# A change to a kernel

A Trainium2 kernel in Tile. Each change is traced through the code before it is run; then its result is given, and at the end why.

## The inputs

From the reference program:

~~~python
kernel_name = 'mk_xattn_ffn_d2_seqx_r8_87b434'
~~~

The reference program's inputs, by name, type and shape:

~~~text
x: float32 [32, 64, 512]
ctx_4096: float32 [32, 64, 512]
L0_xattn_Wq: float32 [512, 4096]
L0_xattn_bq: float32 [4096]
L0_xattn_Wkv: float32 [512, 2048]
L0_xattn_bkv: float32 [2048]
L0_xattn_Wo: float32 [4096, 512]
L0_xattn_bo: float32 [512]
L0_ffn_gate_w: float32 [512, 8]
L0_ffn_up_w: float32 [512, 1024]
L0_ffn_down_w: float32 [1024, 512]
L0_ffn_fc1_w: float32 [512, 256]
L0_ffn_fc2_w: float32 [256, 512]
L0_ffn_expert_w: float32 [256, 256]
L0_ffn_ln_gamma: float32 [512]
L0_ffn_ln_beta: float32 [512]
L1_xattn_wq: float32 [512, 512]
L1_xattn_wk: float32 [128, 512]
L1_xattn_wv: float32 [128, 512]
L1_xattn_wo: float32 [512, 512]
L1_xattn_ln_w: float32 [512]
L1_ffn_W_gate: float32 [512, 8]
L1_ffn_b_gate: float32 [8]
L1_ffn_W_e: float32 [8, 512, 512]
L1_ffn_b_e: float32 [8, 512]
~~~

## The kernel

This version passes the check below. Parts that the changes do not touch are left out, as marked.

~~~python
import math
from contextlib import ExitStack
import concourse.bass as bass
import concourse.tile as tile
from concourse import mybir
from concourse.masks import make_identity
from concourse._compat import with_exitstack
F32 = mybir.dt.float32
I32 = mybir.dt.int32
AF = mybir.ActivationFunctionType
ALU = mybir.AluOpType
AX = mybir.AxisListType
PSUM = bass.MemoryType.PSUM
P = 128
T = 2048
HID = 512
KT = HID // P
CH = 512
NC = T // CH
TT = CH // P
NG = 8
NE = 8
EPS = 1e-5
@with_exitstack
def layers(ctx: ExitStack, tc: tile.TileContext, a: dict, out: bass.AP):
    nc = tc.nc
    const = ctx.enter_context(tc.tile_pool(name="const", bufs=1))
    xpool = ctx.enter_context(tc.tile_pool(name="xres", bufs=1))
    work = ctx.enter_context(tc.tile_pool(name="work", bufs=2))
    small = ctx.enter_context(tc.tile_pool(name="small", bufs=4))
    psum = ctx.enter_context(tc.tile_pool(name="psum", bufs=2, space=PSUM))
    dram = ctx.enter_context(tc.tile_pool(name="dram", bufs=1, space=bass.MemoryType.DRAM))
    arena = xpool.tile([P, NE, KT, HID], F32, tag="arena", name="arena")
    def t8(name):
        return work.tile([P, 4, 512], F32, tag="t8", name=name, bufs=4)
    def t4(name):
        return work.tile([P, 2, 512], F32, tag="t4", name=name, bufs=3)
    def t2(name):
        return work.tile([P, 512], F32, tag="t2", name=name, bufs=7)
    def ps_mm(name):
        return psum.tile([P, 512], F32, tag="mm", name=name, bufs=4)
    def ps_sc(name):
        return psum.tile([P, 512], F32, tag="sc", name=name, bufs=2)
    def ps_tr(name):
        return psum.tile([P, 512], F32, tag="tr", name=name, bufs=2)
# ... lines 46 to 54 stand in the diff
    def rows(ap):
        return ap.rearrange("(k p) n -> p k n", p=P)
    def part(w, at, k, n):
        return w[:, at : at + k * n].rearrange("p (k n) -> p k n", k=k)
    def load_attn0(g):
        w = weights[:, g % 2]
        wq, wk = part(w, 0, KT, 512), part(w, 2048, KT, P)
        wv, wo = part(w, 2560, KT, P), part(w, 3072, 4, HID)
        nc.sync.dma_start(wk, rows(a["Wkv"][:, g * P : (g + 1) * P]))
        nc.sync.dma_start(wq, rows(a["Wq"][:, g * 512 : (g + 1) * 512]))
        nc.sync.dma_start(wv, rows(a["Wkv"][:, (NG + g) * P : (NG + g + 1) * P]))
        nc.sync.dma_start(wo, rows(a["Wo"][g * 512 : (g + 1) * 512, :]))
        return wq, wk, wv, wo
    def load_up():
        w = weights[:, 0]
        up, latent = part(w, 0, KT, 1024), part(w, 4096, KT, 256)
        nc.sync.dma_start(up, rows(a["up_w"]))
        return up, latent
    def fold_latent(dst):
        fc1 = t4("fc1").rearrange("p a (b n) -> p (a b) n", n=256)
        nc.sync.dma_start(fc1, rows(a["fc1_w"]))
        fc1T = t4("fc1T")
        for l in range(2):
            pt = ps_tr(f"pt_fc1_{l}")
# ... lines 79 to 84 left out
        nc.sync.dma_start(expert_w, rows(a["expert_w"]))
        for m in range(KT):
# ... lines 87 to 91 left out
            nc.scalar.copy(dst[:, m, :], pf[:, 0:256])
    def load_down():
        w = weights[:, 1]
        down, fc2 = part(w, 0, 8, HID), part(w, 4096, 2, HID)
        nc.sync.dma_start(down, rows(a["down_w"]))
        nc.sync.dma_start(fc2, rows(a["fc2_w"]))
        return down, fc2
    def load_attn1():
# ... lines 100 to 105 left out
        nc.sync.dma_start(wk, rows(a["wk1"]))
        nc.sync.dma_start(wv, rows(a["wv1"]))
        nc.sync.dma_start(wq, rows(a["wq1"]))
        nc.sync.dma_start(wo, rows(a["wo1"]))
        return wq, wk, wv, wo, kT, vb
    def load_experts():
        for e in range(NE):
            nc.sync.dma_start(arena[:, e], rows(a["W_e"][e]))
    xs, ctxT = [], []
    for c in range(NC):
        for t in range(TT):
# ... lines 117 to 119 left out
            xs.append(x)
        if c == 0:
            w_next = load_attn0(0)
        ct = arena[:, NC + c]
        nc.sync.dma_start(ct, rows(a["ctxT"][:, c * CH : (c + 1) * CH]))
        ctxT.append(ct)
# ... lines 126 to 133 left out
    bo = constant("bo", [P, HID], a["bo"].broadcast_to([P, HID]))
    gate0 = constant("gate0", [P, KT, NE], rows(a["gate_w"]))
    ln_w = constant("ln_w", [P, KT], a["ln_wT"])
    gate1 = constant("gate1", [P, KT, NE], rows(a["W_gate"]))
    b_gate = constant("b_gate", [P, NE], a["b_gate"].broadcast_to([P, NE]))
    head_mask = const.tile([P, NG], F32, tag="head_mask", name="head_mask")
    nc.gpsimd.memset(head_mask, 1.0)
    nc.gpsimd.affine_select(
        out=head_mask, in_=head_mask, compare_op=ALU.is_ge, fill=0.0,
        base=0, pattern=[[-16, NG]], channel_multiplier=1,
    )
    nc.gpsimd.affine_select(
        out=head_mask, in_=head_mask, compare_op=ALU.is_ge, fill=0.0,
        base=15, pattern=[[16, NG]], channel_multiplier=-1,
    )
    half_mask = const.tile([P, 2], F32, tag="half_mask", name="half_mask")
    nc.gpsimd.memset(half_mask, 0.0)
    nc.gpsimd.memset(half_mask[0:64, 0:1], 1.0)
    nc.gpsimd.memset(half_mask[64:128, 1:2], 1.0)
    earlier = const.tile([P, NE, NE], F32, tag="earlier", name="earlier")
    nc.gpsimd.memset(earlier, 1.0)
    nc.gpsimd.affine_select(
        out=earlier, in_=earlier, compare_op=ALU.is_gt, fill=0.0,
        base=0, pattern=[[1, NE], [-1, NE]], channel_multiplier=0,
    )
    before = const.tile([P, P], F32, tag="before", name="before")
    nc.gpsimd.memset(before, 1.0)
    nc.gpsimd.affine_select(
        out=before, in_=before, compare_op=ALU.is_gt, fill=0.0,
        base=0, pattern=[[1, P]], channel_multiplier=-1,
    )
    ones = const.tile([P, P], F32, tag="ones", name="ones")
    nc.gpsimd.memset(ones, 1.0)
    steps = const.tile([P, 64], F32, tag="steps", name="steps")
    nc.gpsimd.iota(
        steps, pattern=[[1, 64]], base=0, channel_multiplier=0,
        allow_small_or_imprecise_dtypes=True,
    )
    GROUPS = [range(0, NC - 1), range(NC - 1, NC)]
    CAP = [len(cs) * CH for cs in GROUPS]
    NB = [2 * cap // P + NE - 1 for cap in CAP]
    xg = [dram.tile([NE * cap, HID], F32, name=f"xg{i}") for i, cap in enumerate(CAP)]
    yg = [dram.tile([nb * P, HID], F32, name=f"yg{i}") for i, nb in enumerate(NB)]
    start_row = const.tile([P, 2, NE], F32, tag="start_row", name="start_row")
    for i, cap in enumerate(CAP):
        nc.gpsimd.iota(
            start_row[:, i, :], pattern=[[cap, NE]], base=0, channel_multiplier=0,
            allow_small_or_imprecise_dtypes=True,
        )
    zero = const.tile([P, P], F32, tag="zero", name="zero")
    nc.gpsimd.memset(zero, 0.0)
    def clear_lists(e):
        for i, cap in enumerate(CAP):
            nc.sync.dma_start(
                xg[i][e * cap : (e + 1) * cap, :].rearrange("(p m) (k n) -> p (m k) n", p=P, n=P),
# ... lines 189 to 212 stand in the diff
        mv, rstd = row_stats(tiles, name)
        if res is None:
            res = t8(f"fT_{name}")
        for t, x in enumerate(tiles):
            h = t2(f"h_{name}_{t}")
            nc.vector.tensor_scalar(
                h, x, mv[:, t, 0:1], rstd[:, t : t + 1], ALU.subtract, ALU.mult
            )
            pt = ps_tr(f"pt_{name}_{t}").rearrange("p (k n) -> p k n", k=KT)
            for k in range(KT):
# ... lines 223 to 229 stand in the diff
        nc.vector.tensor_reduce(mx, p3, AX.X, ALU.max)
        nc.vector.tensor_tensor(d3, p3, mx[:, :, None].broadcast_to([P, 8, 64]), ALU.subtract)
        nc.scalar.activation(dst, dst, AF.Exp, scale=scale)
        sm = small.tile([P, 8], F32, tag="sm", name=f"sm_{name}")
# ... lines 234 to 240 stand in the diff
    def q_pair(qT, p, b):
        return qT.rearrange("p a (b n) -> p (a b) n", n=P)[:, p * 8 + b, :]
    def add_to_x(i, ps):
        nc.vector.tensor_tensor(xs[i], ps, xs[i], ALU.add)
    hT = []
    def attn0_in(c):
        hT.append(normalized_T(c, f"a{c}", res=arena[:, c]))
        for t in range(TT):
            x = xs[c * TT + t]
            nc.gpsimd.tensor_tensor(x, x, bo, ALU.add)
    def attn0_keys(g, c, w):
        n = f"a{g}_{c}"
        pk = ps_mm(f"pk_{n}")
        accumulate_next(pk, [(w[1][:, k, :], ctxT[c][:, k, :]) for k in range(KT)])
        kT = t2(f"kT_{n}")
        nc.scalar.activation(kT, pk, AF.Identity, bias=bkv[:, g : g + 1])
        return kT
    def attn0_queries(g, c, w):
        n = f"a{g}_{c}"
        qT = t8(f"qT_{n}")
        for h in range(4):
            pq = ps_mm(f"pq_{n}_{h}")
            accumulate_next(
                pq, [(w[0][:, k, h * P : (h + 1) * P], hT[c][:, k, :]) for k in range(KT)]
            )
            nc.scalar.activation(
                q_heads(qT, h), pq.rearrange("p (b q) -> p b q", q=64),
                AF.Identity, bias=bq[:, 4 * g + h : 4 * g + h + 1],
            )
        return qT
    def attn0_values(g, c, w):
        n = f"a{g}_{c}"
        pv = ps_mm(f"pv_{n}")
        for t in range(TT):
            s = slice(t * P, (t + 1) * P)
            accumulate_next(pv[:, s], [(ctxT[c][:, k, s], w[2][:, k, :]) for k in range(KT)])
        v = t2(f"v_{n}")
        nc.vector.tensor_copy(v, pv)
        return v
    def attn0_scores(g, c, kT, qT):
        n = f"a{g}_{c}"
        at = t4(f"at_{n}")
        for p in range(2):
            sc = ps_sc(f"sc_{n}_{p}")
            for b in range(8):
                s = slice(b * 64, (b + 1) * 64)
                accumulate_next(sc[:, s], [(q_pair(qT, p, b), kT[:, s])])
            softmax(at[:, p, :], sc, 1.0 / math.sqrt(128), f"{n}_{p}")
        return at
    def attn0_turn(g, c, at):
        n = f"o{g}_{c}"
        atT = work.tile([P, TT, 2, P], F32, tag="t4", name=f"atT_{n}", bufs=3)
# ... lines 293 to 299 stand in the diff
        return atT
    def attn0_mix(g, c, v, atT):
        n = f"o{g}_{c}"
        oT = t8(f"oT_{n}")
        o5 = oT.rearrange("p h (t r q) -> p h t r q", t=TT, r=2)
        for u in range(2):
            po = [ps_mm(f"po_{n}_{u}_{r}") for r in range(2)]
            for i in range(2):
                t = 2 * u + i
                for r in range(2):
                    rr = slice(64 * r, 64 * r + 64)
                    accumulate_next(
                        po[r][:, i * 256 : (i + 1) * 256],
                        [(v[rr, t * P : (t + 1) * P], atT[rr, t, :, :])],
                    )
            for r in range(2):
                p4 = po[r].rearrange("p (t h q) -> p t h q", t=2, h=4)
                for i in range(2):
                    nc.vector.tensor_scalar(
                        o5[:, :, 2 * u + i, r, :], p4[:, i, :, :],
                        bkv[:, NG + g : NG + g + 1], None, ALU.add,
                    )
        return oT
    def attn0_out(g, c, w, oT):
        for t in range(TT):
            pp = ps_mm(f"pp_o{g}_{c}_{t}")
            accumulate_next(
# ... lines 327 to 330 left out
    last = None
    for i in range(NG * NC + 1):
        if i < NG * NC:
            g, c = divmod(i, NC)
            if c == 0:
                w = w_next
        if last is not None:
            gl, cl, wl, vl, atl = last
            atT = attn0_turn(gl, cl, atl)
        if i < NG * NC:
            kT = attn0_keys(g, c, w)
        if last is not None:
            oT = attn0_mix(gl, cl, vl, atT)
        if i < NG * NC:
            qT = attn0_queries(g, c, w)
            if g == 0 and c + 1 < NC:
                attn0_in(c + 1)
            v = attn0_values(g, c, w)
            at = attn0_scores(g, c, kT, qT)
        else:
            gamma, beta = arena[:, 0, 1, :], arena[:, 0, 2, :]
            nc.sync.dma_start(gamma, a["gamma"].broadcast_to([P, HID]))
            nc.sync.dma_start(beta, a["beta"].broadcast_to([P, HID]))
            up, latent = load_up()
            fold_latent(latent)
        if last is not None:
            attn0_out(gl, cl, wl, oT)
        if i < NG * NC:
            last = (g, c, w, v, at)
            if c == 0 and g + 1 < NG:
# ... lines 361 to 364 left out
    def ffn_in(c):
        n = f"f{c}"
        fT = normalized_T(c, n)
        lg = ps_tr(f"lg_{n}")
        for t in range(TT):
            accumulate(
                lg[:, t * NE : (t + 1) * NE],
                [(fT[:, k, t * P : (t + 1) * P], gate0[:, k, :]) for k in range(KT)],
            )
        logits = small.tile([P, TT, NE], F32, tag="lg", name=f"lgs_{n}")
        nc.vector.tensor_copy(
            logits, lg[:, : TT * NE].rearrange("p (t e) -> p t e", t=TT)
        )
        top = small.tile([P, TT, NE], F32, tag="top", name=f"top_{n}")
        for t in range(TT):
            nc.vector.max(top[:, t, :], logits[:, t, :])
        rw = small.tile([P, TT], F32, tag="rw", name=f"rw_{n}")
        nc.vector.tensor_tensor(rw, top[:, :, 0], top[:, :, 1], ALU.add)
        return fT, rw
    def ffn_up(c, fT):
        n = f"f{c}"
        hs = [t8(f"hs_{n}_{i}") for i in range(2)]
        for i in range(8):
# ... lines 388 to 393 left out
            nc.gpsimd.tensor_tensor(hs[i // 4][:, i % 4, :], r, r, ALU.mult)
# ... lines 395 to 402 left out
    def ffn_down(c, rw, hs, eo):
        n = f"f{c}"
        s8 = t8(f"s_{n}")
        for t in range(TT):
            s = slice(t * P, (t + 1) * P)
            pr = ps_sc(f"pr_{n}_{t}")
            accumulate(pr, [(eo[:, l, s], fc2[:, l, :]) for l in range(2)])
            rt = t2(f"rt_{n}_{t}")
            nc.scalar.activation(rt, pr, AF.Copy, scale=rw[:, t : t + 1])
            pd = ps_mm(f"pd_{n}_{t}")
            accumulate(pd, [(hs[i // 4][:, i % 4, s], down[:, i, :]) for i in range(8)])
            nc.vector.tensor_tensor(s8[:, t, :], pd, rt, ALU.add)
        mv, rstd = row_stats([s8[:, t, :] for t in range(TT)], f"{n}o")
        for t in range(TT):
            y = s8[:, t, :]
            nc.vector.tensor_scalar(
                y, y, mv[:, t, 0:1], rstd[:, t : t + 1], ALU.subtract, ALU.mult
            )
            nc.gpsimd.tensor_tensor(y, y, gamma, ALU.mult)
            nc.gpsimd.tensor_tensor(y, y, beta, ALU.add)
            x = xs[c * TT + t]
            nc.gpsimd.tensor_tensor(x, x, y, ALU.add)
    ready = ffn_in(0)
    for c in range(NC):
        fT, rw = ready
# ... lines 428 to 433 stand in the diff
        n = f"k{c}"
        pk = ps_mm(f"pk_{n}")
        accumulate_next(pk, [(wk1[:, k, :], ctxT[c][:, k, :]) for k in range(KT)])
        nc.scalar.copy(kT1[c], pk)
        for u in range(2):
            pv = ps_mm(f"pv_{n}_{u}")
            for i in range(4):
                b = 4 * u + i
                for r in range(2):
                    accumulate_next(
                        pv[64 * r : 64 * r + 64, i * P : (i + 1) * P],
                        [
                            (ctxT[c][:, k, b * 64 : (b + 1) * 64], wv1[:, k, :])
                            for k in range(KT)
# ... lines 448 to 497 stand in the diff
        atT = t4(f"atT_{n}").rearrange("p a (b n) -> p (a b) n", n=P)
        atT = atT.rearrange("p (i r) n -> p i r n", r=2)
# ... lines 500 to 506 stand in the diff
        return atT
# ... lines 508 to 514 stand in the diff
                    atT[:, i, :, :],
                    start=True,
                    stop=True,
                    tile_position=(0, 32 * i),
                )
            )
        nc.scalar.copy(
            oT[:, :, (b % 2) * 64 : (b % 2) * 64 + 64],
            po[:, :256].rearrange("p (j q) -> p j q", j=4),
        )
    def attn1_out(c, t, oT):
        pp = ps_mm(f"pp_{c}_{t}")
        accumulate_next(pp, [(oT[:, j, :], wo1[:, j, :]) for j in range(4)])
        add_to_x(c * TT + t, pp)
    def attn1_queries(c, rT, qT, heads):
        for j in heads:
            pq = ps_mm(f"pq_b{c}_{j}")
            accumulate_next(
                pq, [(wq1[:, k, j * P : (j + 1) * P], rT[:, k, :]) for k in range(KT)]
            )
            nc.scalar.copy(q_heads(qT, j), pq.rearrange("p (b q) -> p b q", q=64))
    counts, slots = {}, {}
    def route_logits(c, fT):
        n = f"e{c}"
        lg = ps_tr(f"lg_{n}")
        for t in range(TT):
            accumulate_next(
                lg[:, t * NE : (t + 1) * NE],
# ... lines 543 to 567 stand in the diff
        i = 0 if c in GROUPS[0] else 1
        cnt = ps_tr(f"cnt_{n}")
        k2 = keep.rearrange("p t e -> p (t e)")
# ... lines 571 to 587 stand in the diff
        i = 0 if c in GROUPS[0] else 1
        for t in tiles:
            for r in range(2):
                nc.gpsimd.indirect_dma_start(
                    out=xg[i],
                    out_offset=bass.IndirectOffsetOnAxis(ap=at[:, r, t : t + 1], axis=0),
                    in_=h[:, t, :],
                    in_offset=None,
# ... lines 596 to 654 stand in the diff
            v = nc.values_load(
                bi[0:1, 1, j : j + 1], engines=[mybir.EngineType.SP],
                min_val=0, max_val=NE * CAP[i] - P,
                skip_runtime_bounds_check_because="an expert's list and a block within it",
            )
            nc.sync.dma_start(xr[:, j - j0, :], xg[i][bass.ds(v, P), :])
        return xr
# ... lines 662 to 668 stand in the diff
        nc.scalar.copy(xT, pt)
        return xT
    def block_expert(i, j, xT, bi):
        n = f"{i}_{j}"
        v = [
            nc.values_load(
                bi[0:1, 0, j : j + 1], engines=[e], min_val=0, max_val=NE - 1,
                skip_runtime_bounds_check_because="a count of lists, cut at NE - 1",
            )
            for e in (mybir.EngineType.PE, mybir.EngineType.DVE)
        ]
        py = ps_mm(f"py_{n}")
        flat = arena.rearrange("p e k n -> p (e k) n")
        accumulate_next(
# ... lines 683 to 689 stand in the diff
        for r in range(2):
            nc.gpsimd.indirect_dma_start(
                out=ys[:, r, :],
                out_offset=None,
                in_=yg[i],
                in_offset=bass.IndirectOffsetOnAxis(ap=at[u][:, r, t : t + 1], axis=0),
# ... lines 696 to 751 stand in the diff
    qT = prep["qT"]
    for i in range(NI + 2):
        c, b = divmod(i, 8)
        if i + 1 < NI:
            kb[i + 1] = attn1_mask(*divmod(i + 1, 8))
        if i < NI:
            if b == 0:
                qT = prep["qT"]
            ats[i] = attn1_scores(c, b, qT, kb.pop(i))
        if 0 < i <= NI:
            atT = attn1_turn(*divmod(i - 1, 8), ats.pop(i - 1))
        if i > 1 and i % 2 == 1:
# ... lines 764 to 815 stand in the diff
    x, ctx_4096, L0_xattn_Wq, L0_xattn_bq, L0_xattn_Wkv, L0_xattn_bkv, L0_xattn_Wo,
    L0_xattn_bo, L0_ffn_gate_w, L0_ffn_up_w, L0_ffn_down_w, L0_ffn_fc1_w, L0_ffn_fc2_w,
    L0_ffn_expert_w, L0_ffn_ln_gamma, L0_ffn_ln_beta, L1_xattn_wq, L1_xattn_wk, L1_xattn_wv,
    L1_xattn_wo, L1_xattn_ln_w, L1_ffn_W_gate, L1_ffn_b_gate, L1_ffn_W_e, L1_ffn_b_e,
):
    import numpy as np
    import concourse.bacc as bacc
    from concourse.bass_utils import run_bass_kernel_spmd
    laid = {
        "x": x.reshape(T, HID),
        "ctxT": ctx_4096.reshape(T, HID).T,
        "Wq": L0_xattn_Wq,
        "bqT": L0_xattn_bq.reshape(32, P).T,
        "Wkv": L0_xattn_Wkv,
        "bkvT": L0_xattn_bkv.reshape(16, P).T,
        "Wo": L0_xattn_Wo,
        "bo": L0_xattn_bo.reshape(1, HID),
        "gate_w": L0_ffn_gate_w,
        "up_w": L0_ffn_up_w,
        "down_w": L0_ffn_down_w,
        "fc1_w": L0_ffn_fc1_w,
        "fc2_w": L0_ffn_fc2_w,
        "expert_w": L0_ffn_expert_w,
        "gamma": L0_ffn_ln_gamma.reshape(1, HID),
        "beta": L0_ffn_ln_beta.reshape(1, HID),
        "wq1": L1_xattn_wq.reshape(NG, 4, 16, HID).transpose(3, 1, 0, 2).reshape(HID, HID),
        "wk1": L1_xattn_wk.T,
        "wv1": L1_xattn_wv.T,
        "wo1": L1_xattn_wo.reshape(HID, NG, 4, 16).transpose(2, 1, 3, 0).reshape(HID, HID),
        "ln_wT": L1_xattn_ln_w.reshape(KT, P).T,
        "W_gate": L1_ffn_W_gate,
        "b_gate": L1_ffn_b_gate.reshape(1, NE),
# ... lines 848 to 863 left out
~~~

## The check

Each version is built for the chip and then run in the instruction-level simulator with its race detector on. The run must end, and the outputs must be finite and agree with the reference within bounds. A version can fail by a data race, a semaphore race, a deadlock, NaN or inf, wrong values, a read of memory that it has not written, or a refusal by the build. The simulator fills memory that was never written with NaN and refuses most reads of bytes that still belong to an earlier tile. Tile gives a tile its slot at its first write; tiles of one tag take their slots in the order in which the code first writes them, while other ready work may be reordered; a deadlock over slots is found when the kernel is built. The race detector takes semaphore waits and drains, with what follows from them, as order. Queue order serves between TensorE's matmuls and transposes, except in the row-tile case below; on another engine it does not order a compute instruction's write after an earlier compute instruction's read, whatever the distance. It also counts as data races, when nothing orders them, two engines on one PSUM bank and 32-partition quadrant, reads included; two matmuls from different row tiles of one tiling mode into one bank and quadrant; and two Pool instructions in which different Q7 cores both read or both write the same 16 partitions, the cores being counted from each operand's start partition. A wait on an engine's compute instruction covers its earlier compute instructions. Most reads of SBUF or PSUM bytes last written under another tensor's name are refused, padding included.

## Change 1, to the kernel above

~~~diff
--- before.py
+++ after.py
@@ -46,9 +46,11 @@
     def accumulate(ps, pairs):
         for i, (lhsT, rhs) in enumerate(pairs):
             nc.tensor.matmul(ps, lhsT, rhs, start=(i == 0), stop=(i == len(pairs) - 1))
+    def pin(ins):
+        return tc.keep_in_program_order(ins)
     def accumulate_next(ps, pairs):
         for i, (lhsT, rhs) in enumerate(pairs):
-            tc.keep_in_program_order(
+            pin(
                 nc.tensor.matmul(ps, lhsT, rhs, start=(i == 0), stop=(i == len(pairs) - 1))
             )
     weights = xpool.tile([P, 2, 5120], F32, tag="weights", name="weights")
@@ -189,24 +191,31 @@
                 zero[:, None, :].broadcast_to([P, cap // P * KT, P]),
             )
     def inv_sqrt(v, name):
-        s = small.tile([P, TT], F32, tag="sqrt", name=f"sq_{name}")
-        nc.scalar.activation(s, v, AF.Sqrt)
         y = small.tile([P, TT], F32, tag="rsqrt", name=f"rs_{name}")
-        nc.vector.reciprocal(y, s)
+        nc.vector.tensor_scalar(
+            y.bitcast(I32), v.bitcast(I32), -0.5, float(0x5F3759DF), ALU.mult, ALU.add
+        )
+        half = small.tile([P, TT], F32, tag="half", name=f"hf_{name}")
+        nc.vector.tensor_scalar(half, v, -0.5, None, ALU.mult)
         u = small.tile([P, TT], F32, tag="newton", name=f"nw_{name}")
-        nc.vector.tensor_tensor(u, v, y, ALU.mult)
-        nc.vector.tensor_tensor(u, u, y, ALU.mult)
-        nc.vector.tensor_scalar(u, u, -0.5, 1.5, ALU.mult, ALU.add)
-        nc.vector.tensor_tensor(y, y, u, ALU.mult)
+        for _ in range(4):
+            nc.vector.tensor_tensor(u, y, y, ALU.mult)
+            nc.vector.tensor_tensor(u, u, half, ALU.mult)
+            nc.vector.scalar_tensor_tensor(y, u, 1.5, y, ALU.add, ALU.mult)
         return y
-    def row_stats(tiles, name):
+    def row_stats(tiles, name, rms=False):
         mv = small.tile([P, TT, 2], F32, tag="mv", name=f"mv_{name}")
         for t, x in enumerate(tiles):
             st = small.tile([P, 6], F32, tag="bnst", name=f"st_{name}_{t}")
             nc.vector.bn_stats(st, x)
             nc.vector.bn_aggr(mv[:, t, :], st)
         v = small.tile([P, TT], F32, tag="var", name=f"v_{name}")
-        nc.vector.tensor_scalar(v, mv[:, :, 1], EPS, None, ALU.add)
+        if rms:
+            nc.vector.tensor_scalar(
+                v, mv[:, :, 1], 1.0 + EPS, EPS * EPS, ALU.mult, ALU.add
+            )
+        else:
+            nc.vector.tensor_scalar(v, mv[:, :, 1], EPS, None, ALU.add)
         return mv, inv_sqrt(v, name)
     def normalized_T(c, name, res=None):
         tiles = xs[c * TT : (c + 1) * TT]
@@ -223,7 +232,7 @@
                 nc.tensor.transpose(pt[:, k, :], h[:, k * P : (k + 1) * P], ident)
             nc.scalar.copy(res[:, :, t * P : (t + 1) * P], pt)
         return res
-    def softmax(dst, ps, scale, name, last=nc.vector):
+    def softmax(dst, ps, scale, name):
         d3 = dst.rearrange("p (g m) -> p g m", g=8)
         p3 = ps.rearrange("p (g m) -> p g m", g=8)
         mx = small.tile([P, 8], F32, tag="mx", name=f"mx_{name}")
@@ -234,7 +243,9 @@
         nc.vector.tensor_reduce(sm, d3, AX.X, ALU.add)
         rs = small.tile([P, 8], F32, tag="rs", name=f"rs_{name}")
         nc.vector.reciprocal(rs, sm)
-        last.tensor_tensor(d3, d3, rs[:, :, None].broadcast_to([P, 8, 64]), ALU.mult)
+        nc.vector.tensor_tensor(d3, d3, rs[:, :, None].broadcast_to([P, 8, 64]), ALU.mult)
+    def chunk_stats(c, name, rms=False):
+        return row_stats(xs[c * TT : (c + 1) * TT], name, rms)
     def q_heads(qT, h):
         v = qT.rearrange("p a (b n) -> p (a b) n", n=P)
         return v[:, (h // 2) * 8 : (h // 2) * 8 + 8, (h % 2) * 64 : (h % 2) * 64 + 64]
@@ -293,7 +304,7 @@
         for p in range(2):
             pt = ps_tr(f"pt_{n}_{p}").rearrange("p (t n) -> p t n", t=TT)
             for t in range(TT):
-                tc.keep_in_program_order(
+                pin(
                     nc.tensor.transpose(pt[:, t, :], at[:, p, t * P : (t + 1) * P], ident)
                 )
             nc.scalar.copy(atT[:, :, p, :], pt)
@@ -428,6 +439,8 @@
         hs, eo = ffn_up(c, fT)
         if c + 1 < NC:
             ready = ffn_in(c + 1)
+        else:
+            stats_b0 = chunk_stats(0, "b0", rms=True)
         ffn_down(c, rw, hs, eo)
     wq1, wk1, wv1, wo1, kT1, vb1 = load_attn1()
     def attn1_keys(c):
@@ -448,50 +461,61 @@
                         ],
                     )
             b = 4 * u
-            nc.vector.tensor_tensor(
-                vb1[c][:, b : b + 4, :].rearrange("p b (g h d) -> p (b g) h d", h=2, d=16),
-                pv.rearrange("p (b h d) -> p b h d", h=2, d=16),
-                half_mask[:, None, :, None].broadcast_to([P, 16, 2, 16]),
-                ALU.mult,
-            )
-    def chunk_stats(c, name, rms=False):
-        mv, rstd = row_stats(xs[c * TT : (c + 1) * TT], name)
-        if rms:
-            ms = small.tile([P, TT], F32, tag="ms", name=f"ms_{name}")
-            nc.vector.tensor_tensor(ms, mv[:, :, 1], rstd, ALU.mult)
-            nc.vector.tensor_tensor(ms, ms, rstd, ALU.mult)
-            nc.vector.tensor_scalar(ms, ms, EPS, None, ALU.add)
-            r = inv_sqrt(ms, f"{name}r")
-            nc.vector.tensor_tensor(rstd, rstd, r, ALU.mult)
-        return mv, rstd
+            pin(
+                nc.vector.tensor_tensor(
+                    vb1[c][:, b : b + 4, :].rearrange("p b (g h d) -> p (b g) h d", h=2, d=16),
+                    pv.rearrange("p (b h d) -> p b h d", h=2, d=16),
+                    half_mask[:, None, :, None].broadcast_to([P, 16, 2, 16]),
+                    ALU.mult,
+                )
+            )
     def norm_row(c, t, stats, h):
         mv, rstd = stats
-        nc.vector.tensor_scalar(
-            h, xs[c * TT + t], mv[:, t, 0:1], rstd[:, t : t + 1], ALU.subtract, ALU.mult
+        pin(
+            nc.vector.tensor_scalar(
+                h, xs[c * TT + t], mv[:, t, 0:1], rstd[:, t : t + 1], ALU.subtract, ALU.mult
+            )
         )
     def turn_row(t, h, res, name):
         pt = ps_tr(f"pt_{name}_{t}").rearrange("p (k n) -> p k n", k=KT)
         for k in range(KT):
-            tc.keep_in_program_order(
+            pin(
                 nc.tensor.transpose(pt[:, k, :], h[:, k * P : (k + 1) * P], ident)
             )
         nc.scalar.copy(res[:, :, t * P : (t + 1) * P], pt)
     def attn1_mask(c, b):
         kb = t2(f"kb_{c}_{b}")
-        nc.gpsimd.tensor_tensor(
-            kb.rearrange("p (g m) -> p g m", g=NG),
-            kT1[c][:, None, b * 64 : (b + 1) * 64].broadcast_to([P, NG, 64]),
-            head_mask[:, :, None].broadcast_to([P, NG, 64]),
-            ALU.mult,
+        pin(
+            nc.gpsimd.tensor_tensor(
+                kb.rearrange("p (g m) -> p g m", g=NG),
+                kT1[c][:, None, b * 64 : (b + 1) * 64].broadcast_to([P, NG, 64]),
+                head_mask[:, :, None].broadcast_to([P, NG, 64]),
+                ALU.mult,
+            )
         )
         return kb
     def attn1_scores(c, b, qT, kb):
         n = f"b{c}_{b}"
         at = t4(f"at_{n}")
+        sc = [ps_sc(f"sc_{n}_{p}") for p in range(2)]
+        d3 = [at[:, p, :].rearrange("p (g m) -> p g m", g=NG) for p in range(2)]
+        rs = [None, None]
         for p in range(2):
-            sc = ps_sc(f"sc_{n}_{p}")
-            accumulate_next(sc, [(q_pair(qT, p, b), kb)])
-            softmax(at[:, p, :], sc, 0.25, f"{n}_{p}", nc.gpsimd)
+            accumulate_next(sc[p], [(q_pair(qT, p, b), kb)])
+        for p in range(2):
+            p3 = sc[p].rearrange("p (g m) -> p g m", g=NG)
+            mx = small.tile([P, NG], F32, tag="mx", name=f"mx_{n}_{p}")
+            pin(nc.vector.tensor_reduce(mx, p3, AX.X, ALU.max))
+            mx = mx[:, :, None].broadcast_to([P, NG, 64])
+            pin(nc.vector.tensor_tensor(d3[p], p3, mx, ALU.subtract))
+            nc.scalar.activation(at[:, p, :], at[:, p, :], AF.Exp, scale=0.25)
+        for p in range(2):
+            sm = small.tile([P, NG], F32, tag="sm", name=f"sm_{n}_{p}")
+            pin(nc.vector.tensor_reduce(sm, d3[p], AX.X, ALU.add))
+            rs = small.tile([P, NG], F32, tag="rs", name=f"rs_{n}_{p}")
+            pin(nc.vector.reciprocal(rs, sm))
+            rs = rs[:, :, None].broadcast_to([P, NG, 64])
+            pin(nc.gpsimd.tensor_tensor(d3[p], d3[p], rs, ALU.mult))
         return at
     def attn1_turn(c, b, at):
         n = f"v{c}_{b}"
@@ -500,7 +524,7 @@
         for p in range(2):
             pt = ps_tr(f"pt_{n}_{p}").rearrange("p (t n) -> p t n", t=4)
             for i in range(4):
-                tc.keep_in_program_order(
+                pin(
                     nc.tensor.transpose(pt[:, i, :], at[:, p, i * P : (i + 1) * P], ident)
                 )
             nc.scalar.copy(atT[:, :, p, :], pt)
@@ -508,7 +532,7 @@
     def attn1_mix(c, b, atT, oT):
         po = ps_mm(f"po_{c}_{b}")
         for i in range(4):
-            tc.keep_in_program_order(
+            pin(
                 nc.tensor.matmul(
                     po[32 * i : 32 * i + 32, :256],
                     vb1[c][:, b, 32 * i : 32 * i + 32],
@@ -543,25 +567,27 @@
                 [(fT[:, k, t * P : (t + 1) * P], gate1[:, k, :]) for k in range(KT)],
             )
         logits = small.tile([P, TT, NE], F32, tag="lg", name=f"lgs_{n}")
-        nc.vector.tensor_tensor(
-            logits,
-            lg[:, : TT * NE].rearrange("p (t e) -> p t e", t=TT),
-            b_gate[:, None, :].broadcast_to([P, TT, NE]),
-            ALU.add,
+        pin(
+            nc.vector.tensor_tensor(
+                logits,
+                lg[:, : TT * NE].rearrange("p (t e) -> p t e", t=TT),
+                b_gate[:, None, :].broadcast_to([P, TT, NE]),
+                ALU.add,
+            )
         )
         rank = small.tile([P, TT, NE], F32, tag="rank", name=f"rank_{n}", bufs=2)
         for t in range(TT):
             other = logits[:, t, None, :].broadcast_to([P, NE, NE])
             own = logits[:, t, :, None].broadcast_to([P, NE, NE])
             same = small.tile([P, NE, NE], F32, tag="same", name=f"same_{n}_{t}", bufs=2)
-            nc.vector.tensor_tensor(same, other, own, ALU.is_equal)
-            nc.vector.tensor_tensor(same, same, earlier, ALU.mult)
+            pin(nc.vector.tensor_tensor(same, other, own, ALU.is_equal))
+            pin(nc.vector.tensor_tensor(same, same, earlier, ALU.mult))
             over = small.tile([P, NE, NE], F32, tag="over", name=f"over_{n}_{t}", bufs=2)
-            nc.vector.tensor_tensor(over, other, own, ALU.is_gt)
-            nc.vector.tensor_tensor(over, over, same, ALU.add)
-            nc.vector.tensor_reduce(rank[:, t, :], over, AX.X, ALU.add)
+            pin(nc.vector.tensor_tensor(over, other, own, ALU.is_gt))
+            pin(nc.vector.tensor_tensor(over, over, same, ALU.add))
+            pin(nc.vector.tensor_reduce(rank[:, t, :], over, AX.X, ALU.add))
         keep = small.tile([P, TT, NE], F32, tag="keep", name=f"keep_{n}")
-        nc.vector.tensor_scalar(keep, rank, 1.5, None, ALU.is_lt)
+        pin(nc.vector.tensor_scalar(keep, rank, 1.5, None, ALU.is_lt))
         return keep
     def route_places(c, keep):
         n = f"e{c}"
@@ -571,17 +597,17 @@
         accumulate_next(cnt[:, 0:32], [(before, k2)])
         accumulate_next(cnt[:, 32:64], [(ones, k2)])
         tot = small.tile([P, 2, TT, NE], F32, tag="tot", name=f"tot_{n}", bufs=2)
-        nc.vector.tensor_copy(tot, cnt[:, 0:64].rearrange("p (i t e) -> p i t e", i=2, t=TT))
+        pin(nc.vector.tensor_copy(tot, cnt[:, 0:64].rearrange("p (i t e) -> p i t e", i=2, t=TT)))
         run = small.tile([P, TT + 1, NE], F32, tag="run", name=f"run_{n}", bufs=2)
         if i in counts:
-            nc.vector.tensor_copy(run[:, 0, :], counts[i])
+            pin(nc.vector.tensor_copy(run[:, 0, :], counts[i]))
         else:
-            nc.vector.memset(run[:, 0, :], 0.0)
-        for t in range(TT):
-            nc.vector.tensor_tensor(run[:, t + 1, :], run[:, t, :], tot[:, 1, t, :], ALU.add)
+            pin(nc.vector.memset(run[:, 0, :], 0.0))
+        for t in range(TT):
+            pin(nc.vector.tensor_tensor(run[:, t + 1, :], run[:, t, :], tot[:, 1, t, :], ALU.add))
         counts[i] = run[:, TT, :]
         pos = small.tile([P, TT, NE], F32, tag="pos", name=f"pos_{n}")
-        nc.vector.tensor_tensor(pos, tot[:, 0], run[:, 0:TT, :], ALU.add)
+        pin(nc.vector.tensor_tensor(pos, tot[:, 0], run[:, 0:TT, :], ALU.add))
         slots[c] = (pos, keep)
         return chosen(pos, keep, start_row[:, i, :], n)
     def route_rows(c, h, at, tiles):
@@ -596,59 +622,72 @@
                 )
     def chosen(pos, keep, offset, name):
         q = small.tile([P, TT, NE], F32, tag="q", name=f"q_{name}", bufs=2)
-        nc.vector.tensor_tensor(q, pos, offset[:, None, :].broadcast_to([P, TT, NE]), ALU.add)
-        nc.vector.tensor_tensor(q, q, keep, ALU.mult)
+        pin(nc.vector.tensor_tensor(q, pos, offset[:, None, :].broadcast_to([P, TT, NE]), ALU.add))
+        pin(nc.vector.tensor_tensor(q, q, keep, ALU.mult))
         two = small.tile([P, 2, TT], F32, tag="two", name=f"two_{name}", bufs=2)
-        nc.vector.tensor_reduce(two[:, 1, :], q, AX.X, ALU.max)
-        nc.vector.tensor_reduce(two[:, 0, :], q, AX.X, ALU.add)
-        nc.vector.tensor_tensor(two[:, 0, :], two[:, 0, :], two[:, 1, :], ALU.subtract)
+        pin(nc.vector.tensor_reduce(two[:, 1, :], q, AX.X, ALU.max))
+        pin(nc.vector.tensor_reduce(two[:, 0, :], q, AX.X, ALU.add))
+        pin(nc.vector.tensor_tensor(two[:, 0, :], two[:, 0, :], two[:, 1, :], ALU.subtract))
         at = small.tile([P, 2, TT], I32, tag=f"at_{name}", name=f"at_{name}", bufs=1)
-        nc.vector.tensor_copy(at, two)
+        pin(nc.vector.tensor_copy(at, two))
         return at
     def close_lists(i):
         n = f"l{i}"
         top = CAP[i] // P
-        lst = small.tile([P, 3, NE], F32, tag="lst", name=f"lst_{n}", bufs=1)
+        lst = small.tile([P, 3, NE], F32, tag="lst", name=f"lst_{n}", bufs=2)
         cmp = small.tile([P, NE, 12], F32, tag="cmp", name=f"cmp_{n}", bufs=1)
-        nc.vector.tensor_scalar(lst[:, 2, :], counts[i], 1.0 / P, None, ALU.mult)
-        nc.vector.tensor_tensor(
-            cmp[:, :, 0:top],
-            lst[:, 2, :, None].broadcast_to([P, NE, top]),
-            steps[:, None, 0:top].broadcast_to([P, NE, top]),
-            ALU.is_gt,
-        )
-        nc.vector.tensor_reduce(lst[:, 0, :], cmp[:, :, 0:top], AX.X, ALU.add)
-        nc.vector.tensor_tensor(
-            cmp[:, :, 0:NE], lst[:, 0, None, :].broadcast_to([P, NE, NE]), earlier, ALU.mult
-        )
-        nc.vector.tensor_reduce(lst[:, 1, :], cmp[:, :, 0:NE], AX.X, ALU.add)
-        nc.vector.tensor_tensor(lst[:, 2, :], lst[:, 0, :], lst[:, 1, :], ALU.add)
+        pin(nc.vector.tensor_scalar(lst[:, 2, :], counts[i], 1.0 / P, None, ALU.mult))
+        pin(
+            nc.vector.tensor_tensor(
+                cmp[:, :, 0:top],
+                lst[:, 2, :, None].broadcast_to([P, NE, top]),
+                steps[:, None, 0:top].broadcast_to([P, NE, top]),
+                ALU.is_gt,
+            )
+        )
+        pin(nc.vector.tensor_reduce(lst[:, 0, :], cmp[:, :, 0:top], AX.X, ALU.add))
+        pin(
+            nc.vector.tensor_tensor(
+                cmp[:, :, 0:NE], lst[:, 0, None, :].broadcast_to([P, NE, NE]), earlier, ALU.mult
+            )
+        )
+        pin(nc.vector.tensor_reduce(lst[:, 1, :], cmp[:, :, 0:NE], AX.X, ALU.add))
+        pin(nc.vector.tensor_tensor(lst[:, 2, :], lst[:, 0, :], lst[:, 1, :], ALU.add))
         nb = NB[i]
         own = small.tile([1, 32, NE], F32, tag="own", name=f"own_{n}", bufs=1)[:, 0:nb, :]
         blk = small.tile([1, 4, 32], F32, tag="blk", name=f"blk_{n}", bufs=1)[:, :, 0:nb]
-        nc.vector.tensor_tensor(
-            own,
-            lst[0:1, 2, None, :].broadcast_to([1, nb, NE]),
-            steps[0:1, 0:nb, None].broadcast_to([1, nb, NE]),
-            ALU.is_le,
-        )
-        nc.vector.tensor_reduce(blk[:, 0, :], own, AX.X, ALU.add)
-        nc.vector.tensor_scalar(blk[:, 0, :], blk[:, 0, :], float(NE - 1), None, ALU.min)
-        nc.vector.tensor_tensor(
-            own, own, lst[0:1, 0, None, :].broadcast_to([1, nb, NE]), ALU.mult
-        )
-        nc.vector.tensor_reduce(blk[:, 1, :], own, AX.X, ALU.add)
-        nc.vector.tensor_tensor(blk[:, 1, :], steps[0:1, 0:nb], blk[:, 1, :], ALU.subtract)
-        nc.vector.tensor_scalar(
-            blk[:, 1, :], blk[:, 1, :], float(top - 1), float(P), ALU.min, ALU.mult
-        )
-        nc.vector.tensor_scalar(blk[:, 2, :], blk[:, 0, :], float(CAP[i]), None, ALU.mult)
-        nc.vector.tensor_tensor(blk[:, 1, :], blk[:, 1, :], blk[:, 2, :], ALU.add)
+        pin(
+            nc.vector.tensor_tensor(
+                own,
+                lst[0:1, 2, None, :].broadcast_to([1, nb, NE]),
+                steps[0:1, 0:nb, None].broadcast_to([1, nb, NE]),
+                ALU.is_le,
+            )
+        )
+        pin(nc.vector.tensor_reduce(blk[:, 0, :], own, AX.X, ALU.add))
+        pin(nc.vector.tensor_scalar(blk[:, 0, :], blk[:, 0, :], float(NE - 1), None, ALU.min))
+        pin(
+            nc.vector.tensor_tensor(
+                own, own, lst[0:1, 0, None, :].broadcast_to([1, nb, NE]), ALU.mult
+            )
+        )
+        pin(nc.vector.tensor_reduce(blk[:, 1, :], own, AX.X, ALU.add))
+        pin(nc.vector.tensor_tensor(blk[:, 1, :], steps[0:1, 0:nb], blk[:, 1, :], ALU.subtract))
+        pin(
+            nc.vector.tensor_scalar(
+                blk[:, 1, :], blk[:, 1, :], float(top - 1), float(P), ALU.min, ALU.mult
+            )
+        )
+        pin(nc.vector.tensor_scalar(blk[:, 2, :], blk[:, 0, :], float(CAP[i]), None, ALU.mult))
+        pin(nc.vector.tensor_tensor(blk[:, 1, :], blk[:, 1, :], blk[:, 2, :], ALU.add))
         bi = small.tile([1, 2, 32], I32, tag="bi", name=f"bi_{n}", bufs=2)[:, :, 0:nb]
-        nc.vector.tensor_copy(bi, blk[:, 0:2, :])
+        pin(nc.vector.tensor_copy(bi, blk[:, 0:2, :]))
+        return bi, lst
+    def token_rows(i, lst):
+        n = f"l{i}"
         off = small.tile([P, NE], F32, tag="off", name=f"off_{n}", bufs=1)
-        nc.vector.tensor_scalar(off, lst[:, 1, :], float(P), None, ALU.mult)
-        return bi, [chosen(*slots[c], off, f"{n}_{c}") for c in GROUPS[i]]
+        pin(nc.vector.tensor_scalar(off, lst[:, 1, :], float(P), None, ALU.mult))
+        return [chosen(*slots[c], off, f"{n}_{c}") for c in GROUPS[i]]
     def load_rows(i, j0, bi):
         xr = t8(f"xr_{i}_{j0}")
         for j in range(j0, min(j0 + 4, NB[i])):
@@ -662,7 +701,7 @@
     def block_turn(i, j, xr):
         pt = ps_tr(f"px_{i}_{j}").rearrange("p (k n) -> p k n", k=KT)
         for k in range(KT):
-            tc.keep_in_program_order(
+            pin(
                 nc.tensor.transpose(pt[:, k, :], xr[:, j % 4, k * P : (k + 1) * P], ident)
             )
         xT = t2(f"xT_{i}_{j}").rearrange("p (k n) -> p k n", k=KT)
@@ -683,7 +722,7 @@
             py, [(xT[:, k, :], flat[:, bass.ds(v[0] * KT + k, 1), :]) for k in range(KT)]
         )
         y = t2(f"y_{n}")
-        nc.vector.tensor_tensor(y, py, be1[:, bass.ds(v[1], 1), :], ALU.add)
+        pin(nc.vector.tensor_tensor(y, py, be1[:, bass.ds(v[1], 1), :], ALU.add))
         nc.scalar.activation(y, y, AF.Relu, scale=0.5)
         nc.scalar.dma_start(yg[i][j * P : (j + 1) * P, :], y)
     def gather(i, u, t, at, ys):
@@ -696,56 +735,70 @@
             )
     def combine(c, t, ys):
         x = xs[c * TT + t]
-        nc.vector.tensor_tensor(ys[:, 0, :], ys[:, 0, :], ys[:, 1, :], ALU.add)
-        nc.vector.tensor_tensor(x, x, ys[:, 0, :], ALU.add)
+        pin(nc.vector.tensor_tensor(ys[:, 0, :], ys[:, 0, :], ys[:, 1, :], ALU.add))
+        pin(nc.vector.tensor_tensor(x, x, ys[:, 0, :], ALU.add))
         nc.sync.dma_start(out[(c * TT + t) * P : (c * TT + t + 1) * P, :], x)
     for k in range(KT):
         nc.scalar.activation(wq1[:, k, :], wq1[:, k, :], AF.Copy, scale=ln_w[:, k : k + 1])
     prep = {}
     def queries_step(c, step):
         n = f"b{c}"
-        if step == 0:
+        if step == "stats":
             prep["stats"] = chunk_stats(c, n, rms=True)
-        elif step in (1, 2):
-            if step == 1:
+        elif step in ("rows0", "rows2"):
+            if step == "rows0":
                 prep["rT"] = t8(f"rT_{n}")
-            for t in (2 * step - 2, 2 * step - 1):
+            t0 = int(step[-1])
+            for t in (t0, t0 + 1):
                 h = t2(f"h_{n}_{t}")
                 norm_row(c, t, prep["stats"], h)
                 turn_row(t, h, prep["rT"], n)
-        elif step == 3:
-            prep["qT"] = t8(f"qT_{n}")
-            attn1_queries(c, prep["rT"], prep["qT"], (0, 1))
-        elif step == 4:
-            attn1_queries(c, prep["rT"], prep["qT"], (2, 3))
+        else:
+            if step == "head0":
+                prep["qT"] = t8(f"qT_{n}")
+            attn1_queries(c, prep["rT"], prep["qT"], (int(step[-1]),))
     def route_step(c, step):
         n = f"e{c}"
-        if step == 0:
+        if step == "stats":
             prep["e"] = chunk_stats(c, n)
-        elif step == 1:
+        elif step == "rows":
             prep["h"], prep["fT"] = t8(f"h_{n}"), t8(f"fT_{n}")
             for t in range(TT):
                 norm_row(c, t, prep["e"], prep["h"][:, t, :])
-        elif step == 2:
+        elif step == "turn":
             for t in range(TT):
                 turn_row(t, prep["h"][:, t, :], prep["fT"], n)
-        elif step == 3:
+        elif step == "logits":
             prep["keep"] = route_logits(c, prep["fT"])
-        elif step == 4:
+        elif step == "places":
             prep["at"] = route_places(c, prep["keep"])
-        elif step in (5, 6):
-            route_rows(c, prep["h"], prep["at"], (2 * step - 10, 2 * step - 9))
-    queries_step(0, 0)
+        else:
+            t0 = int(step[-1])
+            route_rows(c, prep["h"], prep["at"], (t0, t0 + 1))
+    prep["stats"] = stats_b0
     attn1_keys(0)
+    for step in ("rows0", "rows2"):
+        queries_step(0, step)
     attn1_keys(1)
-    queries_step(0, 1)
-    queries_step(0, 2)
+    for step in ("head0", "head1", "head2", "head3"):
+        queries_step(0, step)
     attn1_keys(2)
-    queries_step(0, 3)
-    queries_step(0, 4)
+    queries_step(1, "stats")
     attn1_keys(3)
     load_experts()
     be1 = weights[:, 0, 0 : NE * HID].rearrange("p (e n) -> p e n", e=NE)
+    QUERIES = [
+        [["rows0", "rows2"], [], ["head0"], [], ["head1"], [], ["head2"], ["head3"]],
+        [["rows0", "rows2"], [], ["head0"], ["head1"], ["head2", "head3"], [], [], []],
+        [["rows0", "rows2"], [], ["head0"], ["head1"], ["head2", "head3"], [], [], []],
+        [[]] * 8,
+    ]
+    ROUTE = [
+        [[]] * 8,
+        [[], ["stats"], [], [], ["rows"], ["turn"], ["logits"], ["places", "send0", "send2"]],
+        [[], ["stats"], [], [], ["rows"], ["turn"], ["logits"], ["places", "send0", "send2"]],
+        [[], ["stats"], ["rows"], ["turn"], ["logits"], ["places"], ["send0", "send2"], []],
+    ]
     lists = []
     NI = 8 * NC
     kb, ats, oTs = {0: attn1_mask(0, 0)}, {}, {}
@@ -764,52 +817,55 @@
             cl, bl = divmod(i - 2, 8)
             attn1_out(cl, bl // 2, oTs.pop((i - 2) // 2))
         if i < NI:
-            if c > 0 and b in (1, 2, 3, 4, 5, 6, 7):
-                route_step(c - 1, b - 1)
-            if c + 1 < NC and b in (0, 4, 5, 6, 7):
-                queries_step(c + 1, (0, 4, 5, 6, 7).index(b))
+            for step in QUERIES[c][b]:
+                queries_step(c + 1, step)
+            for step in ROUTE[c][b]:
+                route_step(c - 1, step)
+            if b == 7 and c + 2 < NC:
+                queries_step(c + 2, "stats")
             if c == NC - 1 and b == 1:
                 for e in range(NE):
                     nc.sync.dma_start(
                         be1[:, e, :], a["b_e"][e : e + 1, :].broadcast_to([P, HID])
                     )
-            if c == NC - 1 and b == 6:
-                lists.append(close_lists(0))
+            if c == NC - 1 and b == 7:
+                lists.append([*close_lists(0)])
         if 0 < i <= NI:
             if (i - 1) % 2 == 0:
                 oTs[(i - 1) // 2] = t2(f"oT_{i - 1}").rearrange("p (j q) -> p j q", j=4)
             attn1_mix(*divmod(i - 1, 8), atT, oTs[(i - 1) // 2])
     blocks = [(0, j) for j in range(NB[0])] + [(1, j) for j in range(NB[1])]
-    first, xr = NB[0], {}
-    route_step(NC - 1, 0)
-    route_step(NC - 1, 1)
-    xT, done = None, 0
+    first, xr, turned, done, waiting = NB[0], {}, None, 0, []
+    between = {
+        0: ["stats"], 1: ["rows"], 4: ["turn"], 6: ["logits"], 9: ["places"], 10: ["send0", "send2"]
+    }
     for m in range(len(blocks) + 1):
+        xT = turned
         if m < len(blocks):
             i, j = blocks[m]
-            bi = lists[i][0]
             if j % 4 == 0:
-                xr[i] = load_rows(i, j, bi)
+                xr[i] = load_rows(i, j, lists[i][0])
             turned = block_turn(i, j, xr[i])
         if m > 0:
             il, jl = blocks[m - 1]
             block_expert(il, jl, xT, lists[il][0])
-        xT = turned
-        if m in (4, 5, 6):
-            route_step(NC - 1, m - 2)
-        elif m == 8:
-            route_step(NC - 1, 5)
-            route_step(NC - 1, 6)
-            lists.append(close_lists(1))
-        if m >= first + 3 and done < len(GROUPS[0]) * TT:
+        for step in between.get(m, ()):
+            route_step(NC - 1, step)
+        if m == 11:
+            lists.append([*close_lists(1)])
+        elif m == 13:
+            rows_of = [token_rows(i, lists[i][1]) for i in range(2)]
+        if m > first + 2 and done < len(GROUPS[0]) * TT:
             u, t = divmod(done, TT)
             ys = t4(f"ys_{u}_{t}")
-            gather(0, u, t, lists[0][1], ys)
-            combine(GROUPS[0][u], t, ys)
+            gather(0, u, t, rows_of[0], ys)
+            waiting.append((GROUPS[0][u], t, ys))
             done += 1
+        while waiting and (len(waiting) > 2 or m == len(blocks)):
+            combine(*waiting.pop(0))
     ys = [t8(f"ys_{t}") for t in range(2)]
     for t in range(TT):
-        gather(1, 0, t, lists[1][1], ys[t // 2][:, 2 * (t % 2) : 2 * (t % 2) + 2, :])
+        gather(1, 0, t, rows_of[1], ys[t // 2][:, 2 * (t % 2) : 2 * (t % 2) + 2, :])
     for t in range(TT):
         combine(NC - 1, t, ys[t // 2][:, 2 * (t % 2) : 2 * (t % 2) + 2, :])
 def kernel(
~~~

### Trace

1. The hunks, in order.
- `pin` wraps `tc.keep_in_program_order`; `accumulate_next` uses it.
- `inv_sqrt`: the ScalarE Sqrt and the reciprocal go. An int32 view seeds `y`, four Newton rounds follow; tag `half` replaces `sqrt`.
- `row_stats` gains `rms`; `chunk_stats` moves up and loses tag `ms`.
- `softmax` loses `last`. Transposes and tile-positioned matmuls go through `pin`.
- The FFN loop computes `stats_b0` before the last `ffn_down`.
- Many VectorE and Pool instructions become pinned (vb1, norm_row, mask, scores, routing, lists, expert bias, combine).
- `attn1_scores` opens both `sc` banks, then does both softmaxes in phases.
- `close_lists` returns `bi, lst`; `lst` gets bufs=2; `token_rows` is split off.
- Steps are renamed; tables `QUERIES` and `ROUTE` move them.
- The tail loop uses `between`, `turned` and `waiting`.

2. The seed. `nc.vector.tensor_scalar(y.bitcast(I32), v.bitcast(I32), -0.5, float(0x5F3759DF), ALU.mult, ALU.add)`. The Trainium skill (VectorE) says integer operands are converted to fp32 and are exact only below 2^24. Does that ruin the seed? Bits of a positive v are about 1.0e9, so rounding is up to some 64 units in a 23-bit mantissa, about 1e-5 relative, against the seed's own error of some 3.4%. For v = 1, 0x3F800000 = 1065353216; the seed is 1597463007 - 532676608 = 1064786399, a float near 0.966. Harmless.

3. The rounds: `u = y*y`, `u = u*half` with half = -0.5v, then `scalar_tensor_tensor(y, u, 1.5, y, ALU.add, ALU.mult)`, which is (1.5 - 0.5·v·y²)·y. Relative error goes 3.4e-2, 1.7e-3, 4e-6, then fp32 level; the fourth round is spare. `half` is written before its first read, `u` before its read, `y` by the seed through a view of the same tile. The write of `u` in the next round reads the `y` just made, so it stands behind the reader of the old `u`. All operands are SBUF, starting at partition 0.

4. The RMS form. The old path gave rstd = 1/sqrt(var+E), times 1/sqrt(var/(var+E)+E). The product is 1/sqrt(var + E·var + E²). The new v is `mv[:, :, 1]` times 1+EPS plus EPS*EPS. Identical algebra.

5. `stats_b0 = chunk_stats(0, "b0", rms=True)` is reached at c = 3, before `ffn_down(3)`. Does it read chunk 0 too early? `ffn_down(0)` ran at c = 0 in code order, and `ffn_down(3)` writes only `xs[12..15]`. It must survive `row_stats` of `ffn_down(3)`: tags mv and rsqrt have 4 slots, two live. `queries_step(1, "stats")` comes after rows0 and rows2 of chunk 0 are written, so the overwrite of `prep["stats"]` is safe.

6. Step tables against data. Stats of chunk c+2 are taken at b == 7 of c = 0 and 1, and rows of chunk c+1 at b == 0. c = 0 uses stats(1) from the prologue, c = 1 stats(2), c = 2 stats(3). `QUERIES[3]` is empty. Could chunk c+2 already have been changed by attention 1? `attn1_out` touches cl ≤ c only. Heads: for c = 0, head3 falls at b = 7, and `qT = prep["qT"]` is renewed at b == 0 of the next chunk. All four heads are complete.

7. Route stats at b = 1: i = 8c+1 is odd, and `attn1_out` there handles i-2 = 8c-1, that is bl = 7 and row 3 of chunk c-1. It stands above the steps in the body, so the residual is complete. Places run in order 0 (c=1,b=7), 1, 2 (c=3,b=5), 3 (m=9). `close_lists(0)` at c=3,b=7 sees `counts[0]` from chunk 2.

8. Pinning makes program order binding, so a tag deadlocks if a tile's first write comes before the last access of a tile whose slot it needs and that access stands pinned behind work that waits for the write. At c = 1: qT(1) lives all through; rT(2) from b=0 to b=4; qT(2) from b=2; at b=4 `QUERIES` runs first, so the rT(2) reads precede `rows`, which writes h; fT is first written at `turn`, b=5. Peak: qT(1), qT(2), h, fT = 4. At c = 2, b=0, rT(3) needs one: qT(1) was last read at i = 15, h(0) by the sends at b=7, fT(0) at b=6. Free. c = 3: qT(3), h(2), fT(2).

9. t8 in the tail: xr(0,0) at m=0, h(3) at m=1, fT(3) at m=4, where xr(0,4) is also written; xr(0,0) was last read by `block_turn` at m=3. Peak 3 or 4 even in the worst counting. Two ys at the end follow everything.

10. t4, 3 slots. In the loop: at(i), at(i-1), atT(i-1); atT(i-2) was used up by `attn1_mix` in the previous trip. In the tail `waiting` holds up to 3: m=34, 35, 36 append, and at 36 the length 3 > 2 pops one `combine` before m=37 gathers a new ys. Does the fourth ys meet a full tag? No: the first has been read by the `combine` at m=36. Twelve gathers at m = 34..45; m = 46 drains the rest.

11. t2, 7 slots: kb(i), kb(i+1), two oT at most, and one h at a time in program order, each consumed by its `turn_row`. In the tail: two xT and one y. The count fits.

12. `attn1_scores`: `sc` has bufs 2 and both tiles are open at once. The next call's matmuls wait for these subtracts, each for the one that frees its slot; both are earlier in code. Exp reads `at` after the subtract, and the sum after the exp. The pinned Pool multiply reads SBUF only, which meets the skill's PSUM rule that GpSimd cannot touch PSUM. `rs = [None, None]` is rebound before use. mx, sm and rs take 2 of 4 slots. The pinned Pool order is mask(i+1), then the multiplies of i; mask(i+1) needs only kT1 and a t2 slot, so no cycle arises.

13. Lists. `lst` of list 0 must live from c=3,b=7 to m=13, across `close_lists(1)` at m=11. With the old bufs=1 that would block; the diff writes `bufs=2`. `off` has bufs=1: `token_rows(0)` finishes its `chosen` calls before `token_rows(1)` writes. keep and pos: four chunks each, default 4 slots, all live to m=13, no fifth tile. `run` bufs=2: run(3) takes the slot of run(1), while run(2), read by `close_lists(0)`, is done. `cmp`, `own` and `blk` are consumed within each call; `bi` has 2.

14. Tail indices. NB = 24+7 = 31 and 8+7 = 15, so 46 blocks. List 1 is loaded at m=31, lists[1] exists from m=11, sends at m=10. `xT = turned` at the top of trip m is the transpose of block m-1, as `block_expert` needs. Gathers of `yg[0]` begin at m=34; block 30 is stored at m=31. `rows_of` is set at m=13. Names such as `at_l0_0` and `at_e0` differ, so the bufs=1 tags do not collide.

15. Space: `half` replaces `sqrt` in size, `ms` goes (4 slots), `lst` gains 96 bytes. Growth is a few tens of bytes at most. Whether `keep_in_program_order` treats VectorE and Pool instructions as it does TensorE ones is not printed; nothing shown contradicts it.

16. Weighing. No fault is found. The riskiest new thing is program-order pinning with tight tags, closest at t8 (4 of 4 at c=1,b=5) and t4 (3 of 3 in the tail). These close with the last reads of rT(2) standing at b=4, before `turn` at b=5, and with `while waiting and (len(waiting) > 2 ...)`. The int32 seed is repaired by the Newton rounds. The forecast is a pass, with leftover risk in the unseen behaviour of pinning.

Verdict before the run: it passes the check (chance of passing: 85 in 100).

### Result

The version passed the check.

## Why change 1 passed

A near version deadlocked:

~~~text
DeadlockException: Deadlock detected!
Tile fT_e0_7259 (needed by I-7326, InstTensorCopy from kernel.py::484) is waiting for a slot of tag 't8' of pool 'work' (bufs=4); all of that tag's slots are held by h_e0_7258, qT_b1_6814, qT_b2_7314, rT_b2_7225.
Tile pt_e0_2_7333 (needed by I-7334, InstMatmult from kernel.py::482) is waiting for a slot of tag 'tr' of pool 'psum' (bufs=2); all of that tag's slots are held by pt_e0_0_7321, pt_e0_1_7327.
If the tiles on a line above must be live at the same time, raise bufs= for their tag or give some of them another tag.
  line 904, in kernel: with tile.TileContext(nc) as tc:
~~~

From that version to this one (the hunks that bear on the fault; 4 others are left out):

~~~diff
--- before.py
+++ after.py
@@ -783,11 +784,20 @@
         queries_step(0, step)
     attn1_keys(2)
+    queries_step(1, "stats")
     attn1_keys(3)
     load_experts()
     be1 = weights[:, 0, 0 : NE * HID].rearrange("p (e n) -> p e n", e=NE)
     QUERIES = [
-        ["stats"], [], ["rows0", "rows2"], ["head0"], ["head1"], [], ["head2"], ["head3"],
+        [["rows0", "rows2"], [], ["head0"], [], ["head1"], [], ["head2"], ["head3"]],
+        [["rows0", "rows2"], [], ["head0"], ["head1"], ["head2", "head3"], [], [], []],
+        [["rows0", "rows2"], [], ["head0"], ["head1"], ["head2", "head3"], [], [], []],
+        [[]] * 8,
     ]
-    ROUTE = [[], ["stats"], ["rows"], ["turn"], ["logits"], [], ["places"], ["send0", "send2"]]
+    ROUTE = [
+        [[]] * 8,
+        [[], ["stats"], [], [], ["rows"], ["turn"], ["logits"], ["places", "send0", "send2"]],
+        [[], ["stats"], [], [], ["rows"], ["turn"], ["logits"], ["places", "send0", "send2"]],
+        [[], ["stats"], ["rows"], ["turn"], ["logits"], ["places"], ["send0", "send2"], []],
+    ]
     lists = []
     NI = 8 * NC
@@ -808,8 +818,10 @@
             attn1_out(cl, bl // 2, oTs.pop((i - 2) // 2))
         if i < NI:
-            for step in QUERIES[b] if c + 1 < NC else ():
+            for step in QUERIES[c][b]:
                 queries_step(c + 1, step)
-            for step in ROUTE[b] if c > 0 else ():
+            for step in ROUTE[c][b]:
                 route_step(c - 1, step)
+            if b == 7 and c + 2 < NC:
+                queries_step(c + 2, "stats")
             if c == NC - 1 and b == 1:
                 for e in range(NE):
~~~

The easiest place to break is tag `t8` (`bufs=4`) while chunk 2's queries are prepared beside chunk 0's routing, at c = 1. Pinning here binds TensorE to code order, so a tile whose last reader stands behind work that waits for that tile's slot never frees it, unless another slot of the tag comes free for that work.

The near version shows this. Its one `QUERIES` row put `rows0`/`rows2` at b = 2 and `head3` at b = 7; its `ROUTE` row put `rows` at b = 2 and `turn` at b = 3. At `turn`, `fT_e0` met the four holders printed: `h_e0`, `qT_b1`, `qT_b2`, `rT_b2`. The first two `turn_row` transposes filled both `tr` slots. Their copies into fT could not start, so `pt_e0_2` waited. The remaining head matmuls, which read rT_b2, likely stood pinned behind it. The message prints the holders and the waits; the ordering half comes from the code.

The passing rows for c = 1 are `[["rows0", "rows2"], [], ["head0"], ["head1"], ["head2", "head3"], [], [], []]` and, for routing, `rows` at b = 4 and `turn` at b = 5. The steps of `QUERIES[c][b]` run before those of `ROUTE[c][b]`, so rT's last read precedes both h and fT. At b = 5 the holders are qT(1), qT(2), h and fT: exactly four.

On a chip. No chip run of this version is shown, and a pass in the simulator leaves that open.

The trace in hindsight. Step 8 decided it: it counted `t8` trip by trip and found rT(2) finished at b = 4, before fT at b = 5. That is the cycle the near version ran into.

Two side clauses are false. Step 5, "writes only `xs[12..15]`": `ffn_down(3)` also writes `s8`, `rt` and the `pr` and `pd` banks; of `xs` the range is right. Step 12, "needs only kT1 and a t2 slot": `attn1_mask` also reads `head_mask`, a constant set up at the start, so the conclusion stands.

The result settles step 15's guess that pinned VectorE and Pool instructions build and run here, and the seed doubt of step 2 within the check's bounds.

To carry over. When steps are moved in a kernel whose instructions are pinned to program order, count each tag's live tiles at every trip, and check that the last reader of each holder stands before the first write that needs its slot.
